# A change to a kernel

A Trainium2 kernel in Tile for eight cores. Each change is traced through the code before it is run; then its result is given, and at the end why.

## The inputs

From the reference program:

~~~python
kernel_name = 'mk_decoder_postln_d1_seqx_r8_69216d'
~~~

The reference program's inputs, by name, type and shape, before any split over the cores:

~~~text
x: bfloat16 [2, 256, 256]
ctx_2048: bfloat16 [2, 512, 256]
L0_attn_W_q: bfloat16 [256, 256]
L0_attn_W_kv: bfloat16 [256, 256]
L0_attn_W_o: bfloat16 [256, 256]
L0_xattn_wq: bfloat16 [256, 2048]
L0_xattn_wk: bfloat16 [256, 512]
L0_xattn_wv: bfloat16 [256, 512]
L0_xattn_wo: bfloat16 [2048, 256]
L0_xattn_wk_ctx: bfloat16 [256, 512]
L0_xattn_wv_ctx: bfloat16 [256, 512]
L0_xattn_q_norm_w: bfloat16 [128]
L0_xattn_k_norm_w: bfloat16 [128]
L0_ffn_w_gate: bfloat16 [1024, 256]
L0_ffn_w_up: bfloat16 [1024, 256]
L0_ffn_w_down: bfloat16 [256, 1024]
~~~

## The kernel

This version passes the check below. Parts that the changes do not touch are left out, as marked.

~~~python
import numpy as np
import ml_dtypes
from concourse import mybir
import concourse.bass as bass
BF = mybir.dt.bfloat16
F32 = mybir.dt.float32
U16 = mybir.dt.uint16
I32 = mybir.dt.int32
AF = mybir.ActivationFunctionType
ALU = mybir.AluOpType
AX = mybir.AxisListType
GROUPS = [list(range(8))]
NEG = -1.0e30
SAFE = 60.0
def input_shard_spec():
    g = ("core_a", "core_b")
    r = ("core_a", "core_b", "hbm")
    return {
        "x": ("hbm", None, None),
        "ctx_2048": ("hbm", None, None),
        "L0_xattn_wq": (None, g),
        "L0_xattn_wk": (None, g),
# ... lines 23 to 42 left out
    ft = np.zeros((128, 192))
# ... lines 44 to 49 left out
        ft[c, fa] = ua.T
        ft[c, fb] = ub.T
# ... lines 52 to 57 left out
    ident = np.eye(128)
    ones = np.ones((128, 128))
    tri = np.triu(ones)
    c1 = np.concatenate([ident, ft], 1)
    cen = np.eye(256) - 1.0 / 256
    cen = cen.reshape(2, 128, 256).transpose(1, 0, 2).reshape(128, 512)
    c1b = np.concatenate([tri, ones, bo, gd[0].T, gd[1].T], 1)
# ... lines 65 to 71 left out
    blk = np.zeros((128, 128))
# ... lines 73 to 77 left out
def _quant(nc, pool, x, o, nr, mfrac, maxn, tag, spread, eng=None, am=None):
    v = nc.vector
    eng = eng or v
    kk = 1.5 * 2.0 ** 7 * 2.0 ** -mfrac
    lim = maxn / 4
    P, w = x.shape
    mk = lambda s, nm: pool.tile(s, BF, name=f"{nm}{tag}")
    cb = lambda z: z.rearrange("p (r c b) -> p r c b", r=nr, b=4)
    bc = lambda z: z.rearrange("p (r b c) -> p r b c", r=nr, b=4)
    blocks = lambda z: cb(z).rearrange("p r c b -> p r b c") if spread else bc(z)
    if am is None:
        am = mk([P, nr, 4], "am")
        first = lambda lo=0, hi=nr: v.tensor_reduce(out=am[:, lo:hi], in_=blocks(x)[:, lo:hi], axis=AX.X, op=ALU.max, apply_absolute_value=True)
    else:
        first = None
    pw, iv, xn, ex, t = mk([P, nr, 4], "pw"), mk([P, nr, 4], "iv"), mk([P, w], "xn"), mk([P, w], "ex"), mk([P, w], "tq")
    def scaled(dst, src, z, dst_spread):
        if spread:
            return eng.tensor_tensor(out=cb(dst), in0=cb(src), in1=z[:].unsqueeze(2).broadcast_to([P, nr, 32, 4]), op=ALU.mult)
        d = cb(dst).rearrange("p r c b -> p r b c") if dst_spread else bc(dst)
        return eng.tensor_tensor(out=d, in0=bc(src), in1=z[:].unsqueeze(3).broadcast_to([P, nr, 4, 32]), op=ALU.mult)
    u = lambda z: z[:].bitcast(U16)
    return dict(
        am=first,
        pw=lambda: v.tensor_scalar(out=u(pw), in0=u(am), scalar1=0x7F80, scalar2=None, op0=ALU.bitwise_and),
        iv=lambda: v.tensor_scalar(out=u(iv), in0=u(pw), scalar1=-1.0, scalar2=float(0x7F00), op0=ALU.mult, op1=ALU.add),
        xn=lambda: scaled(xn[:], x, iv, False),
        cl=lambda: v.tensor_scalar(out=xn[:], in0=xn[:], scalar1=lim, scalar2=-lim, op0=ALU.min, op1=ALU.max),
        mk=lambda: v.tensor_scalar(out=u(ex), in0=u(xn), scalar1=0x7F80, scalar2=None, op0=ALU.bitwise_and),
        mx=lambda: v.tensor_scalar(out=ex[:], in0=ex[:], scalar1=0.25, scalar2=kk, op0=ALU.max, op1=ALU.mult),
        ad=lambda: v.tensor_tensor(out=t[:], in0=xn[:], in1=ex[:], op=ALU.add),
        sb=lambda: v.tensor_tensor(out=t[:], in0=t[:], in1=ex[:], op=ALU.subtract),
        ou=lambda: scaled(o, t[:], pw, True),
    )
def kernel(tc, ins, outs):
    nc = tc.nc
    out = outs[0]
    d1, d1b, dc, d2 = (nc.inline_tensor(t, name=f"tab{i}") for i, t in enumerate(_tables()))
    V, S, G, T = nc.vector, nc.scalar, nc.gpsimd, nc.tensor
    ET = mybir.EngineType
    ORDERED = {ET.PE, ET.Activation, ET.DVE}
    I = ins
    with tc.sbuf_pool(name="sb", bufs=1) as sb, tc.sbuf_pool(name="rot", bufs=3) as rot, \
            tc.psum_pool(name="pa", bufs=4) as pa, tc.psum_pool(name="pc", bufs=2) as pcl, tc.psum_pool(name="psc", bufs=2) as psc:
        def st(shape, dt, name):
            return sb.tile(shape, dt, name=name)
        def A(shape, dt, name):
            return pa.tile(shape, dt, name=name, tag="a")
        def C(shape, dt, name):
            return pcl.tile(shape, dt, name=name, tag="c")
        def Q(shape, dt, name):
            return psc.tile(shape, dt, name=name, tag="s")
        def load(eng, shape, src, name):
            t = st(shape, BF, name)
            eng.dma_start(out=t[:], in_=src)
            return t
        kp = lambda ap: ap.rearrange("(k p) d -> p k d", p=128)
        S.preload_act_table_set("natural_log_exp_and_others")
        x_nat = load(nc.sync, [128, 2, 256], kp(I["x"][0]), "x_nat")
        c1 = load(nc.scalar, [128, 320], d1[:, :], "c1")
        wq0 = load(nc.sync, [128, 2, 256], kp(I["L0_attn_W_q"][:, :]), "wq0")
        wkv0 = load(nc.scalar, [128, 2, 256], kp(I["L0_attn_W_kv"][:, :]), "wkv0")
        c1b = load(nc.sync, [128, 640], d1b[:, :], "c1b")
        wo0 = load(nc.gpsimd, [128, 2, 256], kp(I["L0_attn_W_o"][:, :]), "wo0")
        cen = load(nc.sync, [128, 512], dc[:, :], "cen")
        wffn = st([128, 768], BF, "wffn")
        nc.sync.dma_start(out=wffn[:, 0:256], in_=I["L0_ffn_w_gate"][:, :])
        nc.sync.dma_start(out=wffn[:, 256:512], in_=I["L0_ffn_w_up"][:, :])
        ctx = load(nc.gpsimd, [128, 4, 256], kp(I["ctx_2048"][0]), "ctx")
        nc.sync.dma_start(out=wffn[:, 512:768].rearrange("p (k c) -> p k c", k=2), in_=kp(I["L0_ffn_w_down"][:, :]))
        wkvc = st([128, 2, 256], BF, "wkvc")
        nc.sync.dma_start(out=wkvc[:, :, 0:128], in_=kp(I["L0_xattn_wk_ctx"][:, :]))
        nw = st([1, 2, 128], BF, "nw")
        nc.sync.dma_start(out=nw[:, 0, :], in_=I["L0_xattn_q_norm_w"][:].partition_broadcast(1))
        nc.sync.dma_start(out=nw[:, 1, :], in_=I["L0_xattn_k_norm_w"][:].partition_broadcast(1))
        wq = load(nc.gpsimd, [128, 2, 512], kp(I["L0_xattn_wq"][:, :]), "wq")
        c2 = load(nc.sync, [128, 1152], d2[:, :], "c2")
        nc.sync.dma_start(out=wkvc[:, :, 128:256], in_=kp(I["L0_xattn_wv_ctx"][:, :]))
        wkv = st([128, 2, 256], BF, "wkv")
        nc.sync.dma_start(out=wkv[:, :, 0:128], in_=kp(I["L0_xattn_wk"][:, :]))
        nc.sync.dma_start(out=wkv[:, :, 128:256], in_=kp(I["L0_xattn_wv"][:, :]))
        wo = load(nc.sync, [128, 4, 256], kp(I["L0_xattn_wo"][:, :]), "wo")
        ident = c1[:, 0:128]
        ft = c1[:, 128:320]
        tri = c1b[:, 0:128]
        ones = c1b[:, 128:256]
        bones = c1b[:, 256:384]
        gm = (c1b[:, 384:512], c1b[:, 512:640])
        cenv = cen[:].rearrange("p (k c) -> p k c", k=2)
        cosT = c2[:, 0:256]
# ... lines 168 to 172 left out
        blk = c2[:, 1024:1152]
        eps5 = st([128, 1], F32, "eps5")
        V.memset(eps5[:], 1e-5)
        eps6 = st([128, 1], F32, "eps6")
        V.memset(eps6[:], 1e-6)
        va = st([128, 6, 129], BF, "va")
        V.memset(va[:, :, 128:129], 1.0)
        def rsqrt(dst, src, tag, bias=None, scale=1.0, mid=F32):
            l = rot.tile(list(dst.shape), mid, name=f"ln{tag}")
            if bias is None:
                S.activation(out=l[:], in_=src, func=AF.Ln, scale=scale)
            else:
                S.activation(out=l[:], in_=src, func=AF.Ln, bias=bias[0:dst.shape[0], :], scale=scale)
            return S.activation(out=dst, in_=l[:], func=AF.Exp, scale=-0.5)
        tok = lambda t: slice(t * 128, (t + 1) * 128)
        front = tc.manual_schedule(engines=ORDERED)
        front.__enter__()
        xT_p = A([128, 2, 256], BF, "xT_p")
        for k in range(2):
            for t in range(2):
                T.transpose(xT_p[:, k, tok(t)], x_nat[:, t, k * 128:(k + 1) * 128], ident)
        xT = st([128, 2, 256], BF, "xT")
        V.tensor_copy(out=xT[:], in_=xT_p[:])
        wpq = st([128, 2, 256], BF, "wpq")
        wq_p = A([128, 2, 256], F32, "wpq_p")
        for m in range(2):
            for k in range(2):
                T.matmul(wq_p[:, m, k * 128:(k + 1) * 128], lhsT=wq0[:, k, m * 128:(m + 1) * 128], rhs=ft[:, 0:128], start=True, stop=True)
        S.copy(out=wpq[:], in_=wq_p[:])
        wpk = st([128, 2, 384], BF, "wpk")
        for m in range(2):
            w_p = A([128, 384], F32, "wpk_p")
            for k in range(2):
                T.matmul(w_p[:, k * 192:(k + 1) * 192], lhsT=wkv0[:, k, m * 128:(m + 1) * 128], rhs=ft, start=True, stop=True)
            V.tensor_copy(out=wpk[:, m, :], in_=w_p[:])
        kvh = st([128, 2, 2, 192], BF, "kvh")
        ssk = st([128, 2, 2, 8], F32, "ssk")
        rsk1 = st([128, 2, 2, 8], F32, "rsk1")
        rsT = st([128, 2, 256], BF, "rsT")
        q1T = st([128, 2, 2, 128], BF, "q1T")
        prod = st([128, 2, 2, 2, 128], BF, "prod")
        q1_p, kv_p, ssT_p = [], [], []
        def s1_q(t):
            p = A([128, 2, 128], F32, "q1_p")
            q1_p.append(p)
            for o in range(2):
                for k in range(2):
                    T.matmul(p[:, o, :], lhsT=wpq[:, k, o * 128:(o + 1) * 128], rhs=xT[:, k, tok(t)], start=k == 0, stop=k == 1)
        def s1_kv(t):
            p = A([128, 2, 192], F32, "kv1_p")
            kv_p.append(p)
            for k in range(2):
                T.matmul(p[:], lhsT=xT[:, k, tok(t)], rhs=wpk[:, k, :], start=k == 0, stop=k == 1)
        def s1_sqT(t):
            sqT = rot.tile([128, 256], BF, name="sqT")
            S.activation(out=sqT[:], in_=q1_p[t][:].rearrange("p o t -> p (o t)"), func=AF.Square)
            ss = Q([128, 256], F32, "ssT_p")
            ssT_p.append(ss)
            T.matmul(ss[:], lhsT=bones, rhs=sqT[:], start=True, stop=True)
        def s1_sqk(t):
            sq = rot.tile([128, 2, 128], F32, name="sq")
            S.activation(out=sq[:], in_=kv_p[t][:, :, 0:128], func=AF.Square)
            s1_sqs[t] = sq
        s1_sqs = {}
        def s1_red(t):
            V.tensor_reduce(out=ssk[:, t], in_=s1_sqs[t][:].rearrange("p k (a h c) -> p k h a c", a=2, h=8), axis=AX.XY, op=ALU.add)
        def s1_rsk(t):
            rsqrt(rsk1[:, t], ssk[:, t], "s1")
        def s1_rsT(t):
            rsqrt(rsT[:, t], ssT_p[t][:], "qT")
        def s1_norm(t):
            for k in range(2):
                V.tensor_tensor(out=kvh[:, t, k].rearrange("p (a h c) -> p a h c", a=3, h=8),
                                in0=kv_p[t][:, k].rearrange("p (a h c) -> p a h c", a=3, h=8),
                                in1=rsk1[:, t, k].unsqueeze(1).unsqueeze(3).broadcast_to([128, 3, 8, 8]), op=ALU.mult)
        def s1_qn(t):
            V.tensor_tensor(out=q1T[:, t], in0=q1_p[t][:], in1=rsT[:, t].rearrange("p (o t) -> p o t", o=2), op=ALU.mult)
        def s1_scan(t):
            kc = Q([128, 2, 2, 128], F32, "kc_p")
            for j in range(2):
                for k in range(2):
                    c = slice(j * 64, j * 64 + 128)
                    if t == 0:
                        T.matmul(kc[:, j, k, :], lhsT=kvh[:, 0, k, c], rhs=tri, start=True, stop=True)
                    else:
                        T.matmul(kc[:, j, k, :], lhsT=kvh[:, 0, k, c], rhs=ones, start=True, stop=False)
                        T.matmul(kc[:, j, k, :], lhsT=kvh[:, 1, k, c], rhs=tri, start=False, stop=True)
            kcs[t] = kc
        kcs = {}
        def s1_prod(t):
            V.tensor_tensor(out=prod[:, t], in0=kcs[t][:], in1=q1T[:, t].unsqueeze(1).broadcast_to([128, 2, 2, 128]), op=ALU.mult)
        x1T = st([128, 2, 256], BF, "x1T")
        mm = st([128, 2, 2, 256], BF, "mm")
        xc_p = {}
        def s1_res(t):
            p = A([128, 2, 128], F32, "xc_p")
            xc_p[t] = p
            for o in range(2):
                for k in range(2):
                    T.matmul(p[:, o, :], lhsT=cenv[:, k, o * 128:(o + 1) * 128], rhs=xT[:, k, tok(t)], start=(o == 0 and k == 0), stop=False)
        def s1_out(t):
            p = xc_p[t]
            for o in range(2):
                for j in range(2):
                    for k in range(2):
                        T.matmul(p[:, o, :], lhsT=mm[:, j, k, o * 128:(o + 1) * 128], rhs=prod[:, t, j, k, :], start=False, stop=(o == 1 and j == 1 and k == 1))
        def s1_var1(t):
            p = xc_p[t]
            sq = rot.tile([128, 2, 128], BF, name="sqx")
            S.activation(out=sq[:], in_=p[:], func=AF.Square)
            rstd1[t] = sq
        def s1_var2(t):
            sq = rstd1[t]
            v = Q([128, 128], F32, "var_p")
            for o in range(2):
                T.matmul(v[:], lhsT=ones, rhs=sq[:, o, :], start=o == 0, stop=o == 1)
            rstd = rot.tile([128, 128], F32, name="rstd1")
            rsqrt(rstd[:], v[:], "x1", bias=eps5, scale=1.0 / 256)
            rstd1[t] = rstd
        rstd1 = {}
        def s1_apply(t):
            p, rstd = xc_p[t], rstd1[t]
            V.tensor_tensor(out=x1T[:, :, tok(t)], in0=p[:], in1=rstd[:].unsqueeze(1).broadcast_to([128, 2, 128]), op=ALU.mult)
        woT = st([128, 2, 256], BF, "woT")
        def mix1():
            woT_p = C([128, 2, 256], F32, "woT_p")
            for k in range(2):
                for o in range(2):
                    T.matmul(woT_p[:, k, :], lhsT=wo0[:, o, k * 128:(k + 1) * 128], rhs=cenv[:, o, :], start=o == 0, stop=o == 1)
            S.copy(out=woT[:], in_=woT_p[:])
        mps = []
        def mix2():
            for j in range(2):
                m_p = C([128, 2, 256], F32, "mm_p")
                mps.append(m_p)
                for k in range(2):
                    T.matmul(m_p[:, k, :], lhsT=gm[j], rhs=woT[:, k, :], start=True, stop=True)
        def mix3():
            for j in range(2):
                S.copy(out=mm[:, j], in_=mps[j][:])
        kT = st([128, 768], BF, "kT")
        rsk = st([128, 2], F32, "rsk")
        cT = st([128, 2, 512], BF, "cT")
        def ctx_T():
            for k in range(2):
                cp = C([128, 512], BF, "cT_p")
                for t in range(4):
                    T.transpose(cp[:, tok(t)], ctx[:, t, k * 128:(k + 1) * 128], ident)
                cps[k] = cp
        cps = {}
        def ctx_Tc(k):
            V.tensor_copy(out=cT[:, k, :], in_=cps[k][:])
        wcol = st([128, 3], F32, "wcol")
        tabs = st([128, 4, 256], BF, "tabs")
        def norm_tables():
            wc = C([128, 2], F32, "wc_p")
            for j in range(2):
                T.matmul(wc[:, j:j + 1], lhsT=nw[0:1, j, :], rhs=ident[0:1, 0:1], start=True, stop=True)
            V.tensor_copy(out=wcol[:, 0:2], in_=wc[:])
            V.tensor_scalar(out=wcol[:, 2:3], in0=wc[:, 0:1], scalar1=float(128.0 ** -0.5), scalar2=None, op0=ALU.mult)
        def rope_tables():
            for j, w in enumerate((2, 1)):
                G.tensor_scalar(out=tabs[:, 2 * j], in0=cosT, scalar1=wcol[:, w:w + 1], scalar2=1.0, op0=ALU.mult, op1=ALU.mult)
                last = G.tensor_scalar(out=tabs[:, 2 * j + 1], in0=sinT, scalar1=wcol[:, w:w + 1], scalar2=1.0, op0=ALU.mult, op1=ALU.mult)
            return last.ins
        cx = {}
        def ctx_k1a():
            p = C([128, 512], F32, "ck_p")
            for k in range(2):
                T.matmul(p[:], lhsT=wkvc[:, k, 0:128], rhs=cT[:, k, :], start=k == 0, stop=k == 1)
            cx["p"] = p
        def ctx_k1b():
            p = cx["p"]
            sq = st([128, 512], BF, "sqc")
            S.activation(out=sq[:], in_=p[:], func=AF.Square)
            cx.update(p=p, sq=sq)
        def ctx_k2():
            sq = cx["sq"]
            ps = Q([128, 512], F32, "cs_p")
            T.matmul(ps[:], lhsT=ones, rhs=sq[:], start=True, stop=True)
            cx.update(ps=ps)
        def ctx_ln():
            cx["ln"] = st([128, 512], F32, "lnc")
            S.activation(out=cx["ln"][:], in_=cx["ps"][:], func=AF.Ln, bias=eps6[:], scale=1.0 / 128)
        def ctx_exp():
            cx["rs"] = st([128, 512], BF, "rsc")
            S.activation(out=cx["rs"][:], in_=cx["ln"][:], func=AF.Exp, scale=-0.5)
        def ctx_kT():
            V.scalar_tensor_tensor(out=kT[:, 0:512], in0=cx["p"][:], scalar=wcol[:, 1:2], in1=cx["rs"][:], op0=ALU.mult, op1=ALU.mult)
        def ctx_v():
            pv = C([128, 4, 128], F32, "cv_p")
            for t in range(4):
                for k in range(2):
                    T.matmul(pv[:, t, :], lhsT=cT[:, k, tok(t)], rhs=wkvc[:, k, 128:256], start=k == 0, stop=k == 1)
            cx["pv"] = pv
        def ctx_vc():
            V.tensor_copy(out=va[:, 0:4, 0:128], in_=cx["pv"][:])
        flag = st([1, 1], I32, "flag")
        def bound_flag():
            wm = st([1, 2], F32, "wm")
            V.tensor_reduce(out=wm[:], in_=nw[:], axis=AX.X, op=ALU.max, apply_absolute_value=True)
            bound = st([1, 1], F32, "bound")
            V.tensor_tensor(out=bound[:], in0=wm[:, 0:1], in1=wm[:, 1:2], op=ALU.mult)
            V.tensor_scalar(out=flag[:], in0=bound[:], scalar1=float(128.0 ** 0.5), scalar2=SAFE, op0=ALU.mult, op1=ALU.is_gt)
        qT = st([128, 2, 4, 128], BF, "qT")
        oT = st([128, 4, 256], BF, "oT")
        qp, kvp, sqs, rsq, tabq = {}, {}, {}, {}, {}
        bc4 = lambda z: z.unsqueeze(1).broadcast_to([128, 4, 128])
        def proj_q(t):
            p = A([128, 4, 128], F32, "q_p")
            qp[t] = p
            for h in range(4):
                for k in range(2):
                    T.matmul(p[:, h, :], lhsT=wq[:, k, h * 128:(h + 1) * 128], rhs=x1T[:, k, tok(t)], start=k == 0, stop=k == 1)
        def proj_kv(t):
            r = A([128, 4, 128], F32, "kv_p")
            kvp[t] = r
            for k in range(2):
                T.matmul(r[:, 0, :], lhsT=wkv[:, k, 0:128], rhs=x1T[:, k, tok(t)], start=k == 0, stop=k == 1)
            for k in range(2):
                T.matmul(r[:, 1, :], lhsT=x1T[:, k, tok(t)], rhs=wkv[:, k, 128:256], start=k == 0, stop=k == 1)
        def proj_sq(t):
            sq = rot.tile([128, 4, 128], BF, name="sqq")
            S.activation(out=sq[:], in_=qp[t][:], func=AF.Square)
            sk = rot.tile([128, 128], BF, name="sqk")
            S.activation(out=sk[:], in_=kvp[t][:, 0, :], func=AF.Square)
            sqs[t] = (sq, sk)
        def proj_ssq(t):
            ss = (Q if t == 0 else C)([128, 4, 128], F32, "ssq_p")
            T.matmul(ss[:], lhsT=ones, rhs=sqs[t][0][:], start=True, stop=True)
            rsq[t] = ss
        def proj_rs(t):
            rs = rot.tile([128, 512], BF, name="rsq")
            rsqrt(rs[:], rsq[t][:].rearrange("p h t -> p (h t)"), "q", bias=eps6, scale=1.0 / 128)
            rsq[t] = rs
        def proj_rope(t):
            ta = rot.tile([128, 4, 128], BF, name="ta")
            tb = rot.tile([128, 4, 128], BF, name="tb")
            V.tensor_tensor(out=ta[:], in0=qp[t][:], in1=bc4(tabs[:, 0, tok(t)]), op=ALU.mult)
            V.tensor_tensor(out=tb[:], in0=qp[t][:], in1=bc4(tabs[:, 1, tok(t)]), op=ALU.mult)
            tabq[t] = (ta, tb)
        def rope_pe(t):
            ta, tb = tabq[t]
            acc = C([128, 4, 128], F32, "acc_p")
            T.matmul(acc[:], lhsT=ident, rhs=ta[:], start=True, stop=False)
            T.matmul(acc[:], lhsT=perm, rhs=tb[:], start=False, stop=True)
            tabq[t] = acc
        def proj_k(t):
            r = kvp[t]
            ka = rot.tile([128, 128], BF, name="ka")
            kb = rot.tile([128, 128], BF, name="kb")
            V.tensor_tensor(out=ka[:], in0=r[:, 0, :], in1=tabs[:, 2, tok(t)], op=ALU.mult)
            V.tensor_tensor(out=kb[:], in0=r[:, 0, :], in1=tabs[:, 3, tok(t)], op=ALU.mult)
            kab[t] = (ka, kb)
        kab = {}
        def k_pe(t):
            r = kvp[t]
            ka, kb = kab[t]
            T.matmul(r[:, 2, :], lhsT=ident, rhs=ka[:], start=True, stop=False)
            T.matmul(r[:, 2, :], lhsT=perm, rhs=kb[:], start=False, stop=True)
            T.matmul(r[:, 3, 0:1], lhsT=sqs[t][1][:], rhs=ones[:, 0:1], start=True, stop=True)
        def proj_qT(t):
            V.tensor_tensor(out=qT[:, t], in0=tabq[t][:], in1=rsq[t][:].rearrange("p (h t) -> p h t", h=4), op=ALU.mult)
        def proj_kT(t):
            if t == 0:
                S.copy(out=kT[:, 512:640], in_=kvp[t][:, 2, :])
            else:
                V.tensor_copy(out=kT[:, 640:768], in_=kvp[t][:, 2, :])
        def proj_v(t):
            V.tensor_copy(out=va[:, 4 + t, 0:128], in_=kvp[t][:, 1, :])
        def proj_rsk(t):
            rsqrt(rsk[:, t:t + 1], kvp[t][:, 3, 0:1], "k", bias=eps6, scale=1.0 / 128)
        pT = [st([128, 5 + t, 4, 128], BF, f"pT{t}") for t in range(2)]
        ob = {}
        def score(t, c):
            sT = Q([128, 4, 128], F32, "sT")
            diag = c == 4 + t
            if diag:
                T.matmul(sT[:], lhsT=ident, rhs=maskT.unsqueeze(1).broadcast_to([128, 4, 128]), start=True, stop=False)
            T.matmul(sT[:], lhsT=kT[:, c * 128:(c + 1) * 128], rhs=qT[:, t], start=not diag, stop=True)
            S.activation(out=pT[t][:, c], in_=sT[:], func=AF.Exp, scale=rsk[:, c - 4:c - 3] if c >= 4 else 1.0)
        order = ((4, 0, 1, 2, 3), (0, 1, 2, 3, 4, 5))
        def av(t, c):
            first, last = c == order[t][0], c == order[t][-1]
            if first:
                ob[t] = [A([128, 2, 129], F32, "o_p") for _ in range(2)]
            for h in range(4):
                T.matmul(ob[t][h // 2][:, h % 2, :], lhsT=pT[t][:, c, h, :], rhs=va[:, c, :], start=(first and h % 2 == 0), stop=(last and h % 2 == 1))
        ons = {}
        def fin_norm(t):
            on = rot.tile([128, 4, 128], BF, name="on")
            ons[t] = on
            rl = rot.tile([128, 2, 2], F32, name="rl")
            for g in (1, 0):
                V.reciprocal(out=rl[:, g, :], in_=ob[t][g][:, :, 128])
            for g in range(2):
                if g and t:
                    for h in (2, 3):
                        S.activation(out=on[:, h, :], in_=ob[t][1][:, h - 2, 0:128], func=AF.Copy, scale=rl[:, 1, h - 2:h - 1])
                else:
                    V.tensor_tensor(out=on[:, 2 * g:2 * g + 2, :], in0=ob[t][g][:, :, 0:128], in1=rl[:, g, :].unsqueeze(2).broadcast_to([128, 2, 128]), op=ALU.mult)
        def fin_T(t):
            op = C([128, 4, 128], BF, "oT_p")
            for h in range(4):
                T.transpose(op[:, h, :], ons[t][:, h, :], ident)
            if t:
                S.copy(out=oT[:, 2:4, tok(t)], in_=op[:, 2:4])
                V.tensor_copy(out=oT[:, 0:2, tok(t)], in_=op[:, 0:2])
            else:
                V.tensor_copy(out=oT[:, :, tok(t)], in_=op[:])
        send = st([128, 8, 2, 32], BF, "send")
        pp, sent = {}, []
        def wo_res(t):
            pp[t] = [C([128, 128], F32, "wo_p"), A([128, 128], F32, "wo_p")]
            for o in range(2):
                T.matmul(pp[t][o][:], lhsT=qident, rhs=x1T[:, o, tok(t)], start=True, stop=False)
        def wo_out(t):
            for o in range(2):
                for h in range(4):
                    T.matmul(pp[t][o][:], lhsT=wo[:, h, o * 128:(o + 1) * 128], rhs=oT[:, h, tok(t)], start=False, stop=h == 3)
            for o in range(2):
                dst = send[:, :, o, 16 * t:16 * t + 16]
                src = pp[t][o][:].rearrange("p (j s) -> p s j", s=8)
                if o:
                    sent.append(S.copy(out=dst, in_=src))
                else:
                    V.tensor_copy(out=dst, in_=src)
        def warm(n, junk):
            for _ in range(n):
                last = T.matmul(junk[:], lhsT=ident, rhs=c2[:, 0:512], start=True, stop=True)
            return last.ins
        wfq = st([128, 768], BF, "wfq")
        wsend = st([128, 768], BF, "wsend")
        wall = st([128, 8, 768], BF, "wall")
        def weights_T():
            wt = C([128, 768], BF, "wt_p")
            for j in range(6):
                T.transpose(wt[:, j * 128:(j + 1) * 128], wfq[:, j * 128:(j + 1) * 128], ident)
            wts.append(wt)
        wts = []
        def weights_up():
            wt = wts[0]
            V.tensor_copy(out=wsend[:, 0:512].rearrange("p (k c b) -> p k b c", k=4, b=4), in_=wt[:, 0:512].rearrange("p (k b c) -> p k b c", k=4, b=4))
        def weights_down():
            wt = wts[0]
            wd = st([128, 1], F32, "wd")
            V.tensor_reduce(out=wd[:], in_=wt[:, 512:768], axis=AX.X, op=ALU.add)
            V.tensor_scalar(out=wd[:], in0=wd[:], scalar1=-1.0 / 256, scalar2=None, op0=ALU.mult)
            V.tensor_scalar(out=wsend[:, 512:768], in0=wt[:, 512:768], scalar1=wd[:], scalar2=None, op0=ALU.add)
        def centre_wo():
            w, src = 128, wo
            while w:
                dst = st([128, 4, w], F32, f"ws{w}")
                G.tensor_tensor(out=dst[:], in0=src[:, :, 0:w], in1=src[:, :, w:2 * w], op=ALU.add)
                w, src = w // 2, dst
            wm4 = st([128, 4, 1], BF, "wm4")
            G.tensor_scalar(out=wm4[:], in0=src[:], scalar1=1.0 / 256, scalar2=1.0, op0=ALU.mult, op1=ALU.mult)
            G.tensor_tensor(out=wo[:], in0=wo[:], in1=wm4[:].broadcast_to([128, 4, 256]), op=ALU.subtract)
        wqs = _quant(nc, sb, wffn[:], wfq[:], 6, 1, 6.0, "w", False, eng=G)
        s1_q(0)
        s1_kv(0)
        s1_sqT(0)
        s1_sqk(0)
        s1_red(0)
        s1_rsk(0)
        mix1()
        wqs["am"](0, 4)
        s1_rsT(0)
        s1_q(1)
        s1_kv(1)
        s1_norm(0)
        mix2()
        wqs["am"](4, 6)
        wqs["pw"]()
        wqs["iv"]()
        wqs["xn"]()
        s1_qn(0)
        s1_scan(0)
        s1_res(0)
        s1_sqT(1)
        mix3()
        s1_sqk(1)
        s1_prod(0)
        ctx_T()
        ctx_Tc(0)
        ctx_Tc(1)
        s1_red(1)
        s1_out(0)
        s1_var1(0)
        s1_rsk(1)
        norm_tables()
        with tc.issue_after(rope_tables()):
            centre_wo()
        s1_var2(0)
        s1_norm(1)
        ctx_k1a()
        ctx_k1b()
        s1_apply(0)
        wqs["cl"]()
        s1_scan(1)
        s1_rsT(1)
        wqs["mk"]()
        wqs["mx"]()
        proj_q(0)
        proj_kv(0)
        s1_qn(1)
        ctx_k2()
        s1_prod(1)
        proj_sq(0)
        ctx_ln()
        proj_ssq(0)
        s1_res(1)
        s1_out(1)
        proj_rope(0)
        proj_rs(0)
        proj_k(0)
        rope_pe(0)
        k_pe(0)
        ctx_exp()
        proj_qT(0)
        proj_kT(0)
        proj_rsk(0)
        ctx_kT()
        s1_var1(1)
        score(0, 4)
        s1_var2(1)
        score(0, 0)
        s1_apply(1)
        proj_v(0)
        ctx_v()
        ctx_vc()
        score(0, 1)
        proj_q(1)
        proj_kv(1)
        av(0, 4)
        wqs["ad"]()
        wqs["sb"]()
        wqs["ou"]()
        proj_sq(1)
        score(0, 2)
        av(0, 0)
        proj_ssq(1)
        proj_rope(1)
        proj_rs(1)
        score(0, 3)
        av(0, 1)
        proj_k(1)
        rope_pe(1)
        k_pe(1)
        proj_rsk(1)
        proj_qT(1)
        proj_kT(1)
        proj_v(1)
        av(0, 2)
        score(1, 0)
        av(0, 3)
        fin_norm(0)
        score(1, 1)
        weights_T()
        av(1, 0)
        score(1, 2)
        weights_up()
        weights_down()
        av(1, 1)
        score(1, 3)
        fin_T(0)
        bound_flag()
        av(1, 2)
        score(1, 4)
        wo_res(0)
        av(1, 3)
        score(1, 5)
        wo_out(0)
        wo_res(1)
        av(1, 4)
        av(1, 5)
        fin_norm(1)
        junk = Q([128, 512], F32, "junk_p")
        warm(3, junk)
        fin_T(1)
        warm(2, junk)
        wo_out(1)
        front.__exit__(None, None, None)
        with tc.collective(replica_groups=GROUPS, shared_outs=[wall[:]], sems=1) as cc:
            (recv,) = cc.sems
            cc.remote_dma_broadcast_einops(wall[:], wsend[:], remote_sem=recv, repeat="R p f -> S p R f")
            cc.wait_inc(recv, 16, acquire=[wall[:]])
        _, (unsafe,) = nc.values_load_multi_w_load_instructions(
            flag[:], engines=[ET.PE, ET.Activation, ET.DVE, ET.Pool, ET.SP],
            min_val=0, max_val=1, skip_runtime_bounds_check_because="the flag is the result of a comparison")
        with tc.If(unsafe != 0):
            kn = st([128, 768], BF, "kn")
            V.tensor_copy(out=kn[:, 0:512], in_=kT[:, 0:512])
            for c in (4, 5):
                tp = C([128, 128], BF, "kn_p")
                T.transpose(tp[:], kT[:, c * 128:(c + 1) * 128], ident)
                kr = rot.tile([128, 128], BF, name="kr")
# ... lines 670 to 673 left out
            for t in range(2):
                nk = 5 + t
                for h in range(4):
# ... lines 677 to 683 left out
                    m2 = rot.tile([128, 2], F32, name="m2")
                    V.tensor_reduce(out=m2[:, 0:1], in_=sc0[:], axis=AX.X, op=ALU.max)
                    V.tensor_reduce(out=m2[:, 1:2], in_=sc1[:, 0:n1], axis=AX.X, op=ALU.max)
                    nm = rot.tile([128, 1], F32, name="nm")
                    V.tensor_reduce(out=nm[:], in_=m2[:], axis=AX.X, op=ALU.max, negate=True)
                    pr = rot.tile([128, 768], BF, name="pr")
                    l2 = rot.tile([128, 2], F32, name="l2")
                    S.activation(out=pr[:, 0:512], in_=sc0[:], func=AF.Exp, bias=nm[:], accum_out=l2[:, 0:1])
                    S.activation(out=pr[:, 512:512 + n1], in_=sc1[:, 0:n1], func=AF.Exp, bias=nm[:], accum_out=l2[:, 1:2])
                    ll = rot.tile([128, 1], F32, name="ll")
                    V.tensor_reduce(out=ll[:], in_=l2[:], axis=AX.X, op=ALU.add)
                    rl = rot.tile([128, 1], F32, name="rl2")
# ... lines 696 to 700 left out
                    p2 = rot.tile([128, 768], BF, name="p2")
# ... lines 702 to 709 left out
        got = st([128, 2, 8, 32], BF, "got")
        with tc.collective(replica_groups=GROUPS, shared_outs=[got[:]], sems=1) as cc:
            (recv,) = cc.sems
            cc.remote_dma_broadcast_einops(got[:], send[:], remote_sem=recv, rearrange="R p S o j -> S p o R j")
            cc.wait_inc(recv, 16, acquire=[got[:]])
        back = tc.manual_schedule(engines=ORDERED)
        back.__enter__()
        junk_p = Q([128, 512], F32, "junk_p")
        def inv_std(src, tag):
            junk = rot.tile([64, 256], BF, name=f"junk{tag}")
            ss = rot.tile([64, 1], F32, name=f"ss{tag}")
            S.activation(out=junk[:], in_=src, func=AF.Square, accum_out=ss[:])
            rstd = rot.tile([64, 1], F32, name=f"rstd{tag}")
            S.activation(out=rstd[:], in_=ss[:], func=AF.Abs_reciprocal_sqrt, bias=eps5[0:64, :], scale=1.0 / 256)
            return rstd
        mark = st([1, 16], BF, "mark")
        with tc.issue_after(S.copy(out=mark[:], in_=send[0:1, 7, 1, 16:32]).ins):
            S.preload_act_table_set("abs_reciprocal_sqrt_and_small")
        warm(4, junk_p)
        pxs = [A([64, 256], F32, "x2_p") for _ in range(2)]
        for px in pxs:
            for o in range(2):
                for r in range(4):
                    T.matmul(px[:, o * 128:(o + 1) * 128], lhsT=got[:, o, 2 * r:2 * r + 2, :].rearrange("p r j -> p (r j)"), rhs=blk, start=r == 0, stop=r == 3)
        warm(10, junk_p)
        amr = st([64, 2, 4], F32, "amr")
        V.tensor_reduce(out=amr[:], in_=px[:].rearrange("p (r c b) -> p r b c", r=2, b=4), axis=AX.X, op=ALU.max, apply_absolute_value=True)
        rstd = inv_std(pxs[0][:], "2")
        x2 = st([64, 256], BF, "x2")
        xq = st([64, 256], BF, "xq")
        amx = st([64, 2, 4], BF, "amx")
        half = lambda z, k: z[:, k * 128:(k + 1) * 128]
        qx = [_quant(nc, sb, half(x2, k), half(xq, k), 1, 3, 7.5, f"x{k}", True, am=amx[:, k:k + 1, :]) for k in range(2)]
        V.tensor_scalar(out=amx[:], in0=amr[:], scalar1=rstd[:], scalar2=None, op0=ALU.mult)
        S.activation(out=half(x2, 1), in_=half(pxs[0], 1), func=AF.Copy, scale=rstd[:])
        S.preload_act_table_set("silu_and_others")
        V.tensor_scalar(out=half(x2, 0), in0=half(px, 0), scalar1=rstd[:], scalar2=None, op0=ALU.mult)
        for z in ("pw", "iv", "xn", "cl", "mk", "mx", "ad", "sb", "ou"):
            for k in range(2):
                qx[k][z]()
        xqT = st([128, 2, 64], BF, "xqT")
        xqp = C([128, 2, 64], BF, "xqT_p")
        py = C([64, 256], F32, "y_p")
        for k in range(2):
            T.transpose(xqp[:, k, :], half(xq, k), ident[0:64, 0:64])
        V.tensor_copy(out=xqT[:, 0, :], in_=xqp[:, 0, :])
        S.copy(out=xqT[:, 1, :], in_=xqp[:, 1, :])
# ... lines 757 to 783 left out
        S.copy(out=hT[:, 0], in_=hp[0][:])
        V.tensor_copy(out=hT[:, 1], in_=hp[1][:])
# ... lines 786 to 789 left out
        rstd = inv_std(py[:], "3")
        x3 = st([64, 256], BF, "x3")
        V.tensor_scalar(out=x3[:], in0=py[:], scalar1=rstd[:], scalar2=None, op0=ALU.mult)
# ... lines 793 to 802 left out
~~~

## The check

Each version is built for the chip and then run in the instruction-level simulator with its race detector on. The run must end, and the outputs must be finite and agree with the reference within bounds. A version can fail by a data race, a semaphore race, a deadlock, NaN or inf, wrong values, a read of memory that it has not written, or a refusal by the build. The simulator fills memory that was never written with NaN and refuses most reads of bytes that still belong to an earlier tile. Tile gives a tile its slot at its first write; tiles of one tag take their slots in the order in which the code first writes them, while other ready work may be reordered; a deadlock over slots is found when the kernel is built.

## Change 1, to the kernel above

~~~diff
--- before.py
+++ after.py
@@ -118,7 +118,7 @@
     ORDERED = {ET.PE, ET.Activation, ET.DVE}
     I = ins
     with tc.sbuf_pool(name="sb", bufs=1) as sb, tc.sbuf_pool(name="rot", bufs=3) as rot, \
-            tc.psum_pool(name="pa", bufs=4) as pa, tc.psum_pool(name="pc", bufs=2) as pcl, tc.psum_pool(name="psc", bufs=2) as psc:
+            tc.psum_pool(name="pa", bufs=4) as pa, tc.psum_pool(name="pc", bufs=1) as pcl, tc.psum_pool(name="psc", bufs=3) as psc:
         def st(shape, dt, name):
             return sb.tile(shape, dt, name=name)
         def A(shape, dt, name):
@@ -132,30 +132,30 @@
             eng.dma_start(out=t[:], in_=src)
             return t
         kp = lambda ap: ap.rearrange("(k p) d -> p k d", p=128)
-        S.preload_act_table_set("natural_log_exp_and_others")
+        S.preload_act_table_set("abs_reciprocal_sqrt_and_small")
         x_nat = load(nc.sync, [128, 2, 256], kp(I["x"][0]), "x_nat")
-        c1 = load(nc.scalar, [128, 320], d1[:, :], "c1")
+        c1 = load(nc.sync, [128, 320], d1[:, :], "c1")
+        wkv0 = load(nc.sync, [128, 2, 256], kp(I["L0_attn_W_kv"][:, :]), "wkv0")
         wq0 = load(nc.sync, [128, 2, 256], kp(I["L0_attn_W_q"][:, :]), "wq0")
-        wkv0 = load(nc.scalar, [128, 2, 256], kp(I["L0_attn_W_kv"][:, :]), "wkv0")
-        c1b = load(nc.sync, [128, 640], d1b[:, :], "c1b")
         wo0 = load(nc.gpsimd, [128, 2, 256], kp(I["L0_attn_W_o"][:, :]), "wo0")
         cen = load(nc.sync, [128, 512], dc[:, :], "cen")
+        c1b = load(nc.sync, [128, 640], d1b[:, :], "c1b")
         wffn = st([128, 768], BF, "wffn")
         nc.sync.dma_start(out=wffn[:, 0:256], in_=I["L0_ffn_w_gate"][:, :])
         nc.sync.dma_start(out=wffn[:, 256:512], in_=I["L0_ffn_w_up"][:, :])
-        ctx = load(nc.gpsimd, [128, 4, 256], kp(I["ctx_2048"][0]), "ctx")
         nc.sync.dma_start(out=wffn[:, 512:768].rearrange("p (k c) -> p k c", k=2), in_=kp(I["L0_ffn_w_down"][:, :]))
-        wkvc = st([128, 2, 256], BF, "wkvc")
-        nc.sync.dma_start(out=wkvc[:, :, 0:128], in_=kp(I["L0_xattn_wk_ctx"][:, :]))
         nw = st([1, 2, 128], BF, "nw")
         nc.sync.dma_start(out=nw[:, 0, :], in_=I["L0_xattn_q_norm_w"][:].partition_broadcast(1))
         nc.sync.dma_start(out=nw[:, 1, :], in_=I["L0_xattn_k_norm_w"][:].partition_broadcast(1))
-        wq = load(nc.gpsimd, [128, 2, 512], kp(I["L0_xattn_wq"][:, :]), "wq")
         c2 = load(nc.sync, [128, 1152], d2[:, :], "c2")
-        nc.sync.dma_start(out=wkvc[:, :, 128:256], in_=kp(I["L0_xattn_wv_ctx"][:, :]))
+        ctx = load(nc.sync, [128, 4, 256], kp(I["ctx_2048"][0]), "ctx")
+        wkvc = st([128, 2, 256], BF, "wkvc")
+        nc.sync.dma_start(out=wkvc[:, :, 0:128], in_=kp(I["L0_xattn_wk_ctx"][:, :]))
+        wq = load(nc.sync, [128, 2, 512], kp(I["L0_xattn_wq"][:, :]), "wq")
         wkv = st([128, 2, 256], BF, "wkv")
         nc.sync.dma_start(out=wkv[:, :, 0:128], in_=kp(I["L0_xattn_wk"][:, :]))
         nc.sync.dma_start(out=wkv[:, :, 128:256], in_=kp(I["L0_xattn_wv"][:, :]))
+        nc.sync.dma_start(out=wkvc[:, :, 128:256], in_=kp(I["L0_xattn_wv_ctx"][:, :]))
         wo = load(nc.sync, [128, 4, 256], kp(I["L0_xattn_wo"][:, :]), "wo")
         ident = c1[:, 0:128]
         ft = c1[:, 128:320]
@@ -184,27 +184,41 @@
             else:
                 S.activation(out=l[:], in_=src, func=AF.Ln, bias=bias[0:dst.shape[0], :], scale=scale)
             return S.activation(out=dst, in_=l[:], func=AF.Exp, scale=-0.5)
+        def arsqrt(dst, src, bias=None, scale=1.0):
+            if bias is None:
+                return S.activation(out=dst, in_=src, func=AF.Abs_reciprocal_sqrt, scale=scale)
+            return S.activation(out=dst, in_=src, func=AF.Abs_reciprocal_sqrt, bias=bias[0:dst.shape[0], :], scale=scale)
         tok = lambda t: slice(t * 128, (t + 1) * 128)
         front = tc.manual_schedule(engines=ORDERED)
         front.__enter__()
+        zero = st([128, 512], BF, "zero")
+        V.memset(zero[:], 0.0)
+        def spin(n, width=512):
+            z = Q([128, 512], F32, "spin_p")
+            for _ in range(n):
+                T.matmul(z[:, 0:width], lhsT=zero[:, 0:128], rhs=zero[:, 0:width], start=True, stop=True)
+        spin(5)
         xT_p = A([128, 2, 256], BF, "xT_p")
         for k in range(2):
             for t in range(2):
                 T.transpose(xT_p[:, k, tok(t)], x_nat[:, t, k * 128:(k + 1) * 128], ident)
         xT = st([128, 2, 256], BF, "xT")
         V.tensor_copy(out=xT[:], in_=xT_p[:])
+        wpk = st([128, 2, 384], BF, "wpk")
+        for m in range(2):
+            w_p = A([128, 384], F32, "wpk_p")
+            for k in range(2):
+                T.matmul(w_p[:, k * 192:(k + 1) * 192], lhsT=wkv0[:, k, m * 128:(m + 1) * 128], rhs=ft, start=True, stop=True)
+            if m:
+                V.tensor_copy(out=wpk[:, m, :], in_=w_p[:])
+            else:
+                S.copy(out=wpk[:, m, :], in_=w_p[:])
         wpq = st([128, 2, 256], BF, "wpq")
         wq_p = A([128, 2, 256], F32, "wpq_p")
         for m in range(2):
             for k in range(2):
                 T.matmul(wq_p[:, m, k * 128:(k + 1) * 128], lhsT=wq0[:, k, m * 128:(m + 1) * 128], rhs=ft[:, 0:128], start=True, stop=True)
         S.copy(out=wpq[:], in_=wq_p[:])
-        wpk = st([128, 2, 384], BF, "wpk")
-        for m in range(2):
-            w_p = A([128, 384], F32, "wpk_p")
-            for k in range(2):
-                T.matmul(w_p[:, k * 192:(k + 1) * 192], lhsT=wkv0[:, k, m * 128:(m + 1) * 128], rhs=ft, start=True, stop=True)
-            V.tensor_copy(out=wpk[:, m, :], in_=w_p[:])
         kvh = st([128, 2, 2, 192], BF, "kvh")
         ssk = st([128, 2, 2, 8], F32, "ssk")
         rsk1 = st([128, 2, 2, 8], F32, "rsk1")
@@ -237,9 +251,9 @@
         def s1_red(t):
             V.tensor_reduce(out=ssk[:, t], in_=s1_sqs[t][:].rearrange("p k (a h c) -> p k h a c", a=2, h=8), axis=AX.XY, op=ALU.add)
         def s1_rsk(t):
-            rsqrt(rsk1[:, t], ssk[:, t], "s1")
+            arsqrt(rsk1[:, t], ssk[:, t])
         def s1_rsT(t):
-            rsqrt(rsT[:, t], ssT_p[t][:], "qT")
+            arsqrt(rsT[:, t], ssT_p[t][:])
         def s1_norm(t):
             for k in range(2):
                 V.tensor_tensor(out=kvh[:, t, k].rearrange("p (a h c) -> p a h c", a=3, h=8),
@@ -287,7 +301,7 @@
             for o in range(2):
                 T.matmul(v[:], lhsT=ones, rhs=sq[:, o, :], start=o == 0, stop=o == 1)
             rstd = rot.tile([128, 128], F32, name="rstd1")
-            rsqrt(rstd[:], v[:], "x1", bias=eps5, scale=1.0 / 256)
+            arsqrt(rstd[:], v[:], bias=eps5, scale=1.0 / 256)
             rstd1[t] = rstd
         rstd1 = {}
         def s1_apply(t):
@@ -299,26 +313,27 @@
             for k in range(2):
                 for o in range(2):
                     T.matmul(woT_p[:, k, :], lhsT=wo0[:, o, k * 128:(k + 1) * 128], rhs=cenv[:, o, :], start=o == 0, stop=o == 1)
-            S.copy(out=woT[:], in_=woT_p[:])
+            woTs.append(woT_p)
+        woTs = []
+        def mix1b():
+            S.copy(out=woT[:], in_=woTs[0][:])
         mps = []
-        def mix2():
-            for j in range(2):
-                m_p = C([128, 2, 256], F32, "mm_p")
-                mps.append(m_p)
-                for k in range(2):
-                    T.matmul(m_p[:, k, :], lhsT=gm[j], rhs=woT[:, k, :], start=True, stop=True)
+        def mix2(j):
+            m_p = (Q if j else C)([128, 2, 256], F32, "mm_p")
+            mps.append(m_p)
+            for k in range(2):
+                T.matmul(m_p[:, k, :], lhsT=gm[j], rhs=woT[:, k, :], start=True, stop=True)
         def mix3():
             for j in range(2):
                 S.copy(out=mm[:, j], in_=mps[j][:])
         kT = st([128, 768], BF, "kT")
         rsk = st([128, 2], F32, "rsk")
         cT = st([128, 2, 512], BF, "cT")
-        def ctx_T():
-            for k in range(2):
-                cp = C([128, 512], BF, "cT_p")
-                for t in range(4):
-                    T.transpose(cp[:, tok(t)], ctx[:, t, k * 128:(k + 1) * 128], ident)
-                cps[k] = cp
+        def ctx_T(k):
+            cp = C([128, 512], BF, "cT_p")
+            for t in range(4):
+                T.transpose(cp[:, tok(t)], ctx[:, t, k * 128:(k + 1) * 128], ident)
+            cps[k] = cp
         cps = {}
         def ctx_Tc(k):
             V.tensor_copy(out=cT[:, k, :], in_=cps[k][:])
@@ -351,12 +366,9 @@
             ps = Q([128, 512], F32, "cs_p")
             T.matmul(ps[:], lhsT=ones, rhs=sq[:], start=True, stop=True)
             cx.update(ps=ps)
-        def ctx_ln():
-            cx["ln"] = st([128, 512], F32, "lnc")
-            S.activation(out=cx["ln"][:], in_=cx["ps"][:], func=AF.Ln, bias=eps6[:], scale=1.0 / 128)
-        def ctx_exp():
+        def ctx_rs():
             cx["rs"] = st([128, 512], BF, "rsc")
-            S.activation(out=cx["rs"][:], in_=cx["ln"][:], func=AF.Exp, scale=-0.5)
+            arsqrt(cx["rs"][:], cx["ps"][:], bias=eps6, scale=1.0 / 128)
         def ctx_kT():
             V.scalar_tensor_tensor(out=kT[:, 0:512], in0=cx["p"][:], scalar=wcol[:, 1:2], in1=cx["rs"][:], op0=ALU.mult, op1=ALU.mult)
         def ctx_v():
@@ -403,7 +415,11 @@
             rsq[t] = ss
         def proj_rs(t):
             rs = rot.tile([128, 512], BF, name="rsq")
-            rsqrt(rs[:], rsq[t][:].rearrange("p h t -> p (h t)"), "q", bias=eps6, scale=1.0 / 128)
+            src = rsq[t][:].rearrange("p h t -> p (h t)")
+            if t:
+                rsqrt(rs[:], src, "q", bias=eps6, scale=1.0 / 128)
+            else:
+                arsqrt(rs[:], src, bias=eps6, scale=1.0 / 128)
             rsq[t] = rs
         def proj_rope(t):
             ta = rot.tile([128, 4, 128], BF, name="ta")
@@ -413,7 +429,7 @@
             tabq[t] = (ta, tb)
         def rope_pe(t):
             ta, tb = tabq[t]
-            acc = C([128, 4, 128], F32, "acc_p")
+            acc = (C if t else Q)([128, 4, 128], F32, "acc_p")
             T.matmul(acc[:], lhsT=ident, rhs=ta[:], start=True, stop=False)
             T.matmul(acc[:], lhsT=perm, rhs=tb[:], start=False, stop=True)
             tabq[t] = acc
@@ -430,18 +446,19 @@
             ka, kb = kab[t]
             T.matmul(r[:, 2, :], lhsT=ident, rhs=ka[:], start=True, stop=False)
             T.matmul(r[:, 2, :], lhsT=perm, rhs=kb[:], start=False, stop=True)
-            T.matmul(r[:, 3, 0:1], lhsT=sqs[t][1][:], rhs=ones[:, 0:1], start=True, stop=True)
+        def k_ss(t):
+            T.matmul(kvp[t][:, 3, 0:1], lhsT=sqs[t][1][:], rhs=ones[:, 0:1], start=True, stop=True)
         def proj_qT(t):
             V.tensor_tensor(out=qT[:, t], in0=tabq[t][:], in1=rsq[t][:].rearrange("p (h t) -> p h t", h=4), op=ALU.mult)
         def proj_kT(t):
-            if t == 0:
-                S.copy(out=kT[:, 512:640], in_=kvp[t][:, 2, :])
-            else:
-                V.tensor_copy(out=kT[:, 640:768], in_=kvp[t][:, 2, :])
+            V.tensor_copy(out=kT[:, 512 + 128 * t:640 + 128 * t], in_=kvp[t][:, 2, :])
         def proj_v(t):
             V.tensor_copy(out=va[:, 4 + t, 0:128], in_=kvp[t][:, 1, :])
         def proj_rsk(t):
-            rsqrt(rsk[:, t:t + 1], kvp[t][:, 3, 0:1], "k", bias=eps6, scale=1.0 / 128)
+            if t:
+                rsqrt(rsk[:, t:t + 1], kvp[t][:, 3, 0:1], "k", bias=eps6, scale=1.0 / 128)
+            else:
+                arsqrt(rsk[:, t:t + 1], kvp[t][:, 3, 0:1], bias=eps6, scale=1.0 / 128)
         pT = [st([128, 5 + t, 4, 128], BF, f"pT{t}") for t in range(2)]
         ob = {}
         def score(t, c):
@@ -472,14 +489,10 @@
                 else:
                     V.tensor_tensor(out=on[:, 2 * g:2 * g + 2, :], in0=ob[t][g][:, :, 0:128], in1=rl[:, g, :].unsqueeze(2).broadcast_to([128, 2, 128]), op=ALU.mult)
         def fin_T(t):
-            op = C([128, 4, 128], BF, "oT_p")
+            op = (Q if t else C)([128, 4, 128], BF, "oT_p")
             for h in range(4):
                 T.transpose(op[:, h, :], ons[t][:, h, :], ident)
-            if t:
-                S.copy(out=oT[:, 2:4, tok(t)], in_=op[:, 2:4])
-                V.tensor_copy(out=oT[:, 0:2, tok(t)], in_=op[:, 0:2])
-            else:
-                V.tensor_copy(out=oT[:, :, tok(t)], in_=op[:])
+            V.tensor_copy(out=oT[:, :, tok(t)], in_=op[:])
         send = st([128, 8, 2, 32], BF, "send")
         pp, sent = {}, []
         def wo_res(t):
@@ -529,89 +542,91 @@
             G.tensor_scalar(out=wm4[:], in0=src[:], scalar1=1.0 / 256, scalar2=1.0, op0=ALU.mult, op1=ALU.mult)
             G.tensor_tensor(out=wo[:], in0=wo[:], in1=wm4[:].broadcast_to([128, 4, 256]), op=ALU.subtract)
         wqs = _quant(nc, sb, wffn[:], wfq[:], 6, 1, 6.0, "w", False, eng=G)
+        spin(1)
+        s1_kv(0)
+        wqs["am"](0, 4)
         s1_q(0)
-        s1_kv(0)
+        mix1()
+        s1_sqk(0)
         s1_sqT(0)
-        s1_sqk(0)
+        norm_tables()
+        rope = rope_tables()
         s1_red(0)
         s1_rsk(0)
-        mix1()
-        wqs["am"](0, 4)
+        mix1b()
         s1_rsT(0)
+        s1_kv(1)
         s1_q(1)
-        s1_kv(1)
         s1_norm(0)
-        mix2()
-        wqs["am"](4, 6)
-        wqs["pw"]()
-        wqs["iv"]()
-        wqs["xn"]()
         s1_qn(0)
+        mix2(0)
         s1_scan(0)
+        mix2(1)
         s1_res(0)
+        mix3()
+        s1_prod(0)
+        s1_sqk(1)
         s1_sqT(1)
-        mix3()
-        s1_sqk(1)
-        s1_prod(0)
-        ctx_T()
+        ctx_T(0)
+        s1_out(0)
         ctx_Tc(0)
+        s1_red(1)
+        s1_var1(0)
+        ctx_T(1)
+        s1_rsk(1)
+        s1_var2(0)
         ctx_Tc(1)
-        s1_red(1)
-        s1_out(0)
-        s1_var1(0)
-        s1_rsk(1)
-        norm_tables()
-        with tc.issue_after(rope_tables()):
-            centre_wo()
-        s1_var2(0)
         s1_norm(1)
+        s1_scan(1)
+        s1_apply(0)
         ctx_k1a()
+        s1_rsT(1)
         ctx_k1b()
-        s1_apply(0)
-        wqs["cl"]()
-        s1_scan(1)
-        s1_rsT(1)
-        wqs["mk"]()
-        wqs["mx"]()
+        s1_qn(1)
         proj_q(0)
         proj_kv(0)
-        s1_qn(1)
+        s1_prod(1)
         ctx_k2()
-        s1_prod(1)
         proj_sq(0)
-        ctx_ln()
+        proj_rope(0)
+        ctx_rs()
         proj_ssq(0)
+        k_ss(0)
         s1_res(1)
         s1_out(1)
-        proj_rope(0)
         proj_rs(0)
         proj_k(0)
+        s1_var1(1)
         rope_pe(0)
         k_pe(0)
-        ctx_exp()
+        s1_var2(1)
+        proj_rsk(0)
+        S.preload_act_table_set("natural_log_exp_and_others")
         proj_qT(0)
         proj_kT(0)
-        proj_rsk(0)
+        score(0, 4)
         ctx_kT()
-        s1_var1(1)
-        score(0, 4)
-        s1_var2(1)
+        s1_apply(1)
         score(0, 0)
-        s1_apply(1)
         proj_v(0)
         ctx_v()
         ctx_vc()
         score(0, 1)
         proj_q(1)
         proj_kv(1)
+        wqs["am"](4, 6)
+        wqs["pw"]()
+        wqs["iv"]()
+        with tc.issue_after(rope):
+            xnw = wqs["xn"]()
+        with tc.issue_after(xnw.ins):
+            centre_wo()
         av(0, 4)
-        wqs["ad"]()
-        wqs["sb"]()
-        wqs["ou"]()
         proj_sq(1)
         score(0, 2)
         av(0, 0)
         proj_ssq(1)
+        k_ss(1)
         proj_rope(1)
         proj_rs(1)
         score(0, 3)
@@ -625,17 +640,23 @@
         proj_v(1)
         av(0, 2)
         score(1, 0)
+        wqs["cl"]()
+        wqs["mk"]()
+        wqs["mx"]()
+        wqs["ad"]()
+        wqs["sb"]()
+        wqs["ou"]()
         av(0, 3)
         fin_norm(0)
         score(1, 1)
-        weights_T()
         av(1, 0)
         score(1, 2)
-        weights_up()
-        weights_down()
         av(1, 1)
         score(1, 3)
         fin_T(0)
+        weights_T()
+        weights_up()
+        weights_down()
         bound_flag()
         av(1, 2)
         score(1, 4)
@@ -643,9 +664,9 @@
         av(1, 3)
         score(1, 5)
         wo_out(0)
-        wo_res(1)
         av(1, 4)
         av(1, 5)
+        wo_res(1)
         fin_norm(1)
         junk = Q([128, 512], F32, "junk_p")
         warm(3, junk)
@@ -726,24 +747,26 @@
         with tc.issue_after(S.copy(out=mark[:], in_=send[0:1, 7, 1, 16:32]).ins):
             S.preload_act_table_set("abs_reciprocal_sqrt_and_small")
         warm(4, junk_p)
-        pxs = [A([64, 256], F32, "x2_p") for _ in range(2)]
-        for px in pxs:
+        pxa = A([64, 256], F32, "x2_p")
+        pxd = [A([64, 128], F32, "x2_p") for _ in range(2)]
+        for dst in ([pxa[:, 0:128], pxa[:, 128:256]], [pxd[0][:], pxd[1][:]]):
             for o in range(2):
                 for r in range(4):
-                    T.matmul(px[:, o * 128:(o + 1) * 128], lhsT=got[:, o, 2 * r:2 * r + 2, :].rearrange("p r j -> p (r j)"), rhs=blk, start=r == 0, stop=r == 3)
+                    T.matmul(dst[o], lhsT=got[:, o, 2 * r:2 * r + 2, :].rearrange("p r j -> p (r j)"), rhs=blk, start=r == 0, stop=r == 3)
         warm(10, junk_p)
         amr = st([64, 2, 4], F32, "amr")
-        V.tensor_reduce(out=amr[:], in_=px[:].rearrange("p (r c b) -> p r b c", r=2, b=4), axis=AX.X, op=ALU.max, apply_absolute_value=True)
-        rstd = inv_std(pxs[0][:], "2")
+        for o in range(2):
+            V.tensor_reduce(out=amr[:, o], in_=pxd[o][:].rearrange("p (c b) -> p b c", b=4), axis=AX.X, op=ALU.max, apply_absolute_value=True)
+        rstd = inv_std(pxa[:], "2")
         x2 = st([64, 256], BF, "x2")
         xq = st([64, 256], BF, "xq")
         amx = st([64, 2, 4], BF, "amx")
         half = lambda z, k: z[:, k * 128:(k + 1) * 128]
         qx = [_quant(nc, sb, half(x2, k), half(xq, k), 1, 3, 7.5, f"x{k}", True, am=amx[:, k:k + 1, :]) for k in range(2)]
         V.tensor_scalar(out=amx[:], in0=amr[:], scalar1=rstd[:], scalar2=None, op0=ALU.mult)
-        S.activation(out=half(x2, 1), in_=half(pxs[0], 1), func=AF.Copy, scale=rstd[:])
+        S.activation(out=half(x2, 1), in_=half(pxa, 1), func=AF.Copy, scale=rstd[:])
         S.preload_act_table_set("silu_and_others")
-        V.tensor_scalar(out=half(x2, 0), in0=half(px, 0), scalar1=rstd[:], scalar2=None, op0=ALU.mult)
+        V.tensor_scalar(out=half(x2, 0), in0=pxd[0][:], scalar1=rstd[:], scalar2=None, op0=ALU.mult)
         for z in ("pw", "iv", "xn", "cl", "mk", "mx", "ad", "sb", "ou"):
             for k in range(2):
                 qx[k][z]()
~~~

### Trace

1. Hunks in order.
 - Pools: `pc` goes from 2 to 1 buffer, `psc` from 2 to 3; `pa` stays 4.
 - Loads: reordered, mostly onto `nc.sync`; the first activation table set changes.
 - `arsqrt`, `zero` and `spin` (tag "s") are added, and the `wpk` block moves before `wpq`.
 - `s1_rsk`, `s1_rsT`, `s1_var2` use `arsqrt`.
 - `mix1` splits into `mix1` (PE, tag "c") and `mix1b` (ACT copy); `mix2(j)` uses "c" for j=0 and "s" for j=1; `ctx_T(k)` is per k.
 - `ctx_ln`/`ctx_exp` become `ctx_rs`; `proj_rs`, `proj_rsk` split by t; `acc_p` for t=0 and `oT_p` for t=1 move to "s"; `k_ss` leaves `k_pe`.
 - The call list is reordered: `norm_tables` and `rope_tables` come early, the quantiser and `centre_wo` late, and a table preload is inserted.
 - Back part: `pxs` becomes `pxa` [64,256] plus two `pxd` [64,128], tag "a"; the reduction runs per half.

2. PSUM space. 4 + 1 + 3 = 8 slots of one bank. `spin_p` [128,512] F32 is 2048 bytes, one bank; `wt_p` [128,768] BF is 1536 bytes. The eight banks per partition of the Trainium skill's PSUM page are exactly filled. Closed.

3. New operands. `zero` is a BF tile in SBUF, written by `V.memset(zero[:], 0.0)` before `spin(5)` reads it as lhsT and rhs. `Abs_reciprocal_sqrt` already serves `inv_std` with a bias tile and scale; the input here is PSUM or SBUF fp32, and outputs are SBUF. `arsqrt` slices `bias[0:128, :]` of `eps5`/`eps6`, both memset earlier. No operand is out of place.

4. Loads. Does each moved load still write its tile before the first read? `c1`, `wkv0`, `ctx`, `wkvc` and `wq` are all issued ahead of `front`, and their readers depend on the tiles. `wkvc[:, :, 128:256]` arrives last but is read only in `ctx_v`. These are ordered by data dependencies.

5. Tag "a" in the front. First writes: `xT_p` slot 0, two `wpk_p` slots 1 and 2, `wpq_p` slot 3, `kv1_p`(0) slot 0, `q1_p`(0) slot 1, `kv1_p`(1) slot 2, `q1_p`(1) slot 3, `xc_p`(0) slot 0. The last needs `kv1_p`(0) finished; its readers `s1_sqk(0)` and `s1_norm(0)` both precede `s1_res(0)`. `q_p`(0) then needs `q1_p`(0), read last by `s1_qn(0)`; `kv_p`(0) needs `kv1_p`(1), read last by `s1_norm(1)`, traced earlier. `xc_p`(1) needs `xc_p`(0), whose `s1_apply(0)` is earlier. No cycle on this tag so far.

6. Tag "c", one slot. First writes in code order: `woT_p` (`mix1`), `wc_p` (`norm_tables`), `mm_p` for j=0, `cT_p`(0), `cT_p`(1), `ck_p`, `cv_p`, `ssq_p`(1), `acc_p`(1), `oT_p`(0), and so on. With a single slot, each first write needs every reader of the preceding tile to have finished. The second pair is the one to run by hand: is `woT_p` free when `wc_p` is written?

7. The only read of `woT_p` is `S.copy(out=woT[:], in_=woTs[0][:])` in `mix1b`. The new call order is `mix1()`, `s1_sqk(0)`, `s1_sqT(0)`, `norm_tables()`, `rope = rope_tables()`, `s1_red(0)`, `s1_rsk(0)`, `mix1b()`. So the matmul `T.matmul(wc[:, j:j + 1], ...)` stands before the copy that frees its slot. That alone is not fatal: PE may wait for ACT. The question is whether ACT can reach the copy.

8. Per engine, under `manual_schedule(engines=ORDERED)` with PE, Activation and DVE held in written order:
 - PE: woT matmuls, the `ssT_p`(0) matmul, the wc matmuls, then `s1_kv(1)`.
 - ACT: Square of `s1_sqk(0)`, Square of `s1_sqT(0)`, `arsqrt(rsk1[:, 0], ssk[:, 0])`, then `mix1b`'s copy.
 - DVE: `am(0,4)`, `V.tensor_copy(out=wcol[:, 0:2], in_=wc[:])`, the `wcol[:, 2:3]` scalar, then `s1_red(0)`, which writes `ssk[:, 0]`.

9. Follow the waits. The wc matmul waits for the `mix1b` copy (slot of "c"). The copy sits behind `s1_rsk(0)` on ACT. That activation reads `ssk[:, 0]`, written by `s1_red(0)`. The reduction sits behind the `wcol` copy on DVE. The `wcol` copy reads `wc`, written by the wc matmul. The ring closes: PE to ACT to DVE to PE. The Trainium skill's PSUM page gives the ScalarE and VectorE queues as strict FIFO, so once issued in this order neither queue can step over its head.

10. Could something open the ring? With the old `bufs=2`, `wc_p` would have had the other slot; the diff sets `pc` to 1. `psc` has a third slot but a different tag, "s", and `norm_tables` still calls `C`. `wc_p` cannot be placed before `woT_p`, since first writes of a tag keep code order. Reordering `s1_red(0)` ahead of the `wcol` copy is excluded by DVE being in `ORDERED`. Nothing printed opens it.

11. Remaining "c" pairs, briefly. `mm_p`(0) follows both `wcol` reads. `cT_p`(0) follows `mix3`; `ctx_T(1)` follows `ctx_Tc(0)`; `ck_p` follows `ctx_Tc(1)`. `ctx_kT` precedes `ctx_v`, `ctx_vc` precedes `proj_ssq(1)`, `proj_rs(1)` precedes `rope_pe(1)`, and `proj_qT(1)` precedes `fin_T(0)`. `weights_T` follows the `oT_p` copy; `wo_res(0)` follows `weights_down`; `wo_res(1)` follows `wo_out(0)`. All these have their readers traced first, so `woT_p`/`wc_p` is the odd pair.

12. `k_ss` before `k_pe`: the column `r[:, 3, 0:1]` is a finished single matmul; a later start in that bank clears bits, not data, per the PSUM page. The values survive until `proj_rsk`.

13. Back part. `amr[:, o]` is [64,4], matching the reduced "p b c" view of a [64,128] tile. `pxa` and two `pxd` need three of four "a" slots. Both copies of the product hold the same numbers. Nothing wrong there. `_tables` and `input_shard_spec` are partly left out and do not bear on this.

14. Weighing: the only fault found is the slot ring of step 9. It depends on no timing and lies in the opening part of the kernel, so it should be met when the build resolves slots, before any value is computed. The forecast is a deadlock over tag "c" between `woT_p` and `wc_p`.

Verdict before the run: it deadlocks (chance of passing: 4 in 100).

### Result

The version deadlocked.

~~~text
concourse.bass_interp.DeadlockException: Deadlock detected!
Tile wc_p_235 (needed by I-236, InstMatmult from kernel.py::345) is waiting for a slot of tag 'c' of pool 'pc' (bufs=1); all of that tag's slots are held by woT_p_224.
If the tiles on a line above must be live at the same time, raise bufs= for their tag or give some of them another tag.
Core 0, ins I-237, InstMatmult from kernel.py::345 deadlocked waiting for instruction I-236, InstMatmult from kernel.py::345 to start in instruction I-237
Core 0, ins I-238, InstTensorCopy from kernel.py::346 deadlocked waiting for instruction I-237, InstMatmult from kernel.py::345 to complete in instruction I-238
Core 0, ins I-238, InstTensorCopy from kernel.py::346 deadlocked waiting for instruction I-236, InstMatmult from kernel.py::345 to complete in instruction I-238
Core 0, ins I-239, InstTensorScalarPtr from kernel.py::347 deadlocked waiting for instruction I-237, InstMatmult from kernel.py::345 to complete in instruction I-239
Core 0, ins I-239, InstTensorScalarPtr from kernel.py::347 deadlocked waiting for instruction I-236, InstMatmult from kernel.py::345 to complete in instruction I-239
Core 0, ins I-239, InstTensorScalarPtr from kernel.py::347 deadlocked waiting for instruction I-238, InstTensorCopy from kernel.py::346 to start in instruction I-239
Core 0, ins I-240, InstTensorScalarPtr from kernel.py::350 deadlocked waiting for instruction I-239, InstTensorScalarPtr from kernel.py::347 to complete in instruction I-240
Core 0, ins I-241, InstTensorScalarPtr from kernel.py::351 deadlocked waiting for instruction I-239, InstTensorScalarPtr from kernel.py::347 to complete in instruction I-241
Core 0, ins I-242, InstTensorScalarPtr from kernel.py::350 deadlocked waiting for instruction I-238, InstTensorCopy from kernel.py::346 to complete in instruction I-242
Core 0, ins I-243, InstTensorScalarPtr from kernel.py::351
~~~

## Trying a fix

Step 9 found this: wc_p_235, needed by I-236, waits for the only slot of tag 'c' in pool 'pc', held by woT_p_224, and I-238 is the wcol copy. A repair must let the freeing copy in mix1b run before norm_tables; moving that call keeps the pools as changed.

~~~diff
--- before.py
+++ after.py
@@ -550,9 +550,9 @@
         s1_sqk(0)
         s1_sqT(0)
+        mix1b()
         norm_tables()
         rope = rope_tables()
         s1_red(0)
         s1_rsk(0)
-        mix1b()
         s1_rsT(0)
         s1_kv(1)
~~~

The ScalarE copy then follows only the two Squares and needs just the woT matmuls, so the slot frees without s1_red(0). The wcol reads then free it for mm_p. Pool sizes and the order of first writes are unchanged, and the printed pairs on tags a, c and s have their readers earlier. The remaining risk is left-out code, likely around y_p and hp, that may need two slots of tag c. Chance of passing: 85 in 100.

The patched version passed the check.

The run confirms the repair for the check; the patched version was not run on a chip. It cures the fault without a larger pool. It places `s1_rsk(0)` behind the woT copy on ScalarE. The wc matmuls have to wait for that copy in either order, since it frees their slot. "A repair must let the freeing copy in mix1b run before norm_tables" is too strict as a rule about the calls: with `s1_red(0)` called before `norm_tables()`, ScalarE could also reach the copy without a result of `wc_p`. "follows only the two Squares" is false: the `wpk` and `wpq` copies also stand earlier on ScalarE. The forecast's risk around `y_p` and `hp` was a guess at left-out lines and did not show.

## Why change 1 failed

The deciding rule comes from the stated Tile behaviour and the code: one slot, first writes of a tag in code order, and engines in `ORDERED` held in written order. Before the change the copy stood inside `mix1()`, and `norm_tables()` was called only after `s1_red(0)` and `s1_rsk(0)`, so the copy waited for nothing behind `wc_p`; `pc` also had two slots.

On a chip. The build stops while the instructions are being ordered, so no program exists and nothing reaches a chip.

The trace in hindsight. The forecast was right, by the right cause. Steps 7 to 9 decided it. Recounted: 4 + 1 + 3 = 8 banks, `wt_p` 1536 bytes, tag "a" slots, the "c" pairs of step 11. In step 4, "arrives last" holds at most among the moved loads, since `wo` is loaded after `wkvc[:, :, 128:256]`. In step 6, `woT_p` and `wc_p` are the first pair of tag "c", not the second. In step 1, "the quantiser" comes late except for `wqs["am"](0, 4)`, which moves earlier. Step 9 cites hardware FIFO queues, but the written order of `ORDERED` already suffices. The pass of the patched version shows that steps 2 and 11 to 13 hid no further fault that the check catches. Nothing decisive rested on left-out lines.

To carry over. When a PSUM pool is cut to one buffer and a tile's evacuation is split from its matmuls, check for each next tile of that tag whether the freeing copy can be reached on its ordered engine without the next tile's own results.
